# A change to a kernel

A Trainium2 kernel in raw Bass. Each change is traced through the code before it is run; then its result is given, and at the end why.

## The inputs

The reference program's inputs, by name, type and shape:

~~~text
x: float32 [32, 112, 256]
ctx_1024: float32 [32, 375, 256]
mask_BxS2_bk1: bool [32, 375]
L0_attn_q_a: float32 [16, 256, 64]
L0_attn_q_b: float32 [16, 64, 16]
L0_attn_k_a: float32 [16, 256, 64]
L0_attn_k_b: float32 [16, 64, 16]
L0_attn_v_w: float32 [256, 256]
L0_attn_v_b: float32 [256]
L0_attn_o_w: float32 [256, 256]
L0_attn_o_b: float32 [256]
L0_xattn_Wq: float32 [256, 512]
L0_xattn_Wkv: float32 [256, 1024]
L0_xattn_Wo: float32 [512, 256]
L0_xattn_ln_x_g: float32 [256]
L0_xattn_ln_x_b: float32 [256]
L0_xattn_ln_l_g: float32 [256]
L0_xattn_ln_l_b: float32 [256]
L0_xattn_ln_o_g: float32 [256]
L0_xattn_ln_o_b: float32 [256]
L0_ffn_router_w: float32 [256, 8]
L0_ffn_router_b: float32 [8]
L0_ffn_W1: float32 [8, 256, 128]
L0_ffn_b1: float32 [8, 128]
L0_ffn_W2: float32 [8, 128, 256]
L0_ffn_b2: float32 [8, 256]
L1_attn_W_DQ: float32 [256, 64]
L1_attn_W_UQ: float32 [64, 256]
L1_attn_W_QR: float32 [64, 128]
L1_attn_W_DKV: float32 [256, 64]
L1_attn_W_UK: float32 [64, 256]
L1_attn_W_UV: float32 [64, 256]
L1_attn_W_KR: float32 [256, 8]
L1_attn_W_O: float32 [256, 256]
L1_xattn_Wq: float32 [256, 256]
L1_xattn_Wk: float32 [256, 256]
L1_xattn_Wv: float32 [256, 256]
L1_xattn_Wo: float32 [256, 256]
L1_xattn_bo: float32 [256]
L1_ffn_wq: float32 [256, 256]
L1_ffn_wk: float32 [256, 256]
L1_ffn_wv: float32 [256, 256]
L1_ffn_wp: float32 [256, 256]
L1_ffn_wo: float32 [256, 256]
L1_ffn_ln1_g: float32 [256]
L1_ffn_ln1_b: float32 [256]
L1_ffn_ln2_g: float32 [256]
L1_ffn_ln2_b: float32 [256]
L1_ffn_sel_w: float32 [256, 32]
L1_ffn_keys: float32 [32, 256, 128]
L1_ffn_values: float32 [32, 128, 256]
~~~

## The kernel

This version passes the check below. Parts that the changes do not touch are left out, as marked.

~~~python
from contextlib import ExitStack
import numpy as np
import concourse.bass as bass
from concourse import mybir
F32 = mybir.dt.float32
U8 = mybir.dt.uint8
ACT = mybir.ActivationFunctionType
ALU = mybir.AluOpType
AX_X = mybir.AxisListType.X
P = 128
T = 112
D = 256
DC = D // P
H = 16
HD = D // H
SLOT = 32
HS = P // SLOT
HG = H // HS
S2 = 375
CC = 3
CK = S2 // CC
KQ = S2 + T
XH, XD = 8, 64
# ... lines 24 to 27 left out
RPW = RP + 1
EPS = 1e-5
BIG = 1.5e38
CONST = {}
# ... lines 32 to 41 left out
TOKENS = 32 * T
TILES = TOKENS * K1 // P + E1 - 1
PADDED = TILES + 1
REGION = TOKENS
FAR = 1e7
PART = {}
for _name, _width in (("earlier", T), ("upto", E1), ("slot0", E1), ("reply", 4 * K1), ("step", TOKENS // P), ("tile", PADDED), ("limit", TILES)):
# ... lines 49 to 51 left out
def constants():
    c = np.zeros((P, TABLE_W), np.float32)
    def put(name, a):
        at, width = (CONST if name in CONST else PART)[name]
# ... lines 56 to 62 left out
    put("keep0", np.tile(np.where(causal, BIG, -BIG), (1, HS)))
    put("keep1T", np.tile(np.where(causal.T, 80.0, -1e30), (1, HS)))
    inv = (1.0 / np.float32(10000.0) ** (np.arange(0, HD, 2, dtype=np.float32) / np.float32(HD))).astype(np.float32)
    at = np.concatenate([np.arange(S2), np.arange(T)]).astype(np.float32)
    ang = (at[:, None] * inv[None, :]).astype(np.float32)
    put("cosX", np.tile(np.cos(ang).T, (P // 8, 1)))
    put("sinX", np.concatenate([np.tile(-np.sin(ang).T, (8, 1)), np.tile(np.sin(ang).T, (8, 1))]))
# ... lines 70 to 91 left out
    put("slot0", np.tile(np.arange(E1) * REGION + 1, (P, 1)))
    put("reply", np.arange(T)[:, None] * K1 + (np.arange(4)[:, None] * T * K1 + np.arange(K1)[None, :]).reshape(1, -1))
    put("step", np.tile(np.arange(TOKENS // P) * P, (P, 1)))
    put("tile", np.tile(np.arange(PADDED), (P, 1)))
# ... lines 96 to 145 left out
def at_least(eng, sem, n):
    if not isinstance(n, int) or n > 0:
        eng.wait_ge(sem, n)
# ... lines 149 to 170 left out
def decoder(nc, t):
    NB = t["x"].shape[0]
    whole = ExitStack()
    with whole:
# ... lines 175 to 190 left out
        X = sb("residual", [P, NB, D])
        C = sb("constants", [P, CONST_W])
        half = sb("minus_half", [P, 4])
        def const(name, parts=P):
            at, width = CONST[name]
# ... lines 196 to 219 left out
def load_layer0(nc, G, stack, background):
    t, NB = G["t"], G["NB"]
# ... lines 222 to 241 left out
    with ExitStack() as own:
        sbt, psum, sem = G["alloc"](own, "p0")
        low = {n: (sbt(f"{n}a", [P, H // 2, D]), sbt(f"{n}b", [P, H // 2, 2 * HD])) for n in ("q", "k")}
        bank = [psum(f"bank{i}") for i in range(4)]
# ... lines 246 to 273 left out
        def _(pool):
            for n in ("q", "k"):
                pool.memset(low[n][1][:], 0.0).then_inc(low_zeroed, 1)
            pool.memset(G["half"][:], -0.5).then_inc(zeroed, 1)
# ... lines 278 to 285 left out
        def _(pe):
            for i, n in enumerate("qk"):
                pe.wait_ge(loaded[n], 48)
                for c in range(DC):
                    for g in range(H // 2):
                        last = nc.tensor.matmul(bank[2 * i + c][:, g * 2 * HD:(g + 1) * 2 * HD],
                                                low[n][0][:, g, c * P:(c + 1) * P], low[n][1][:, g, :],
                                                start=True, stop=True)
                    last.then_inc(folded, 1)
# ... lines 295 to 307 left out
        self.age = {name: self.NORMALISE if name in normalise or name in self.BANKLESS else
                    self.FINISH + (name in late) if name in ("spread", "project") else self.PREPARE for name in names}
# ... lines 310 to 316 left out
def frames(eng, NB, body, chain=None, ahead=AHEAD, behind=BEHIND, turns=2, unroll=None):
# ... lines 318 to 335 left out
def attention(nc, G, stack, cfg):
    NB, const = G["NB"], G["const"]
    plan = cfg.plan
# ... lines 339 to 357 left out
    scored, scores_free, maxed, tops_ready = sem("scored"), sem("scores_free"), sem("maxed"), sem("tops_ready")
    exped, turned, copied, valued = sem("exped"), sem("turned"), sem("copied"), sem("valued")
# ... lines 360 to 371 left out
    def pieces(part, e, par, s, *more, skip=None):
        for name in plan.steps.get(s, ()):
            age = plan.age[name]
# ... lines 375 to 392 left out
    def _(pe):
        cfg.pe_start(pe)
        def body(e, par):
            for s in range(U):
# ... lines 397 to 400 left out
                if unit(e, s, 2):
                    b, u, n = unit(e, s, 2)
                    pe.wait_ge(exped, n + 1)
# ... lines 404 to 421 left out
    def _(act):
        cfg.act_start(act)
        def body(e, par):
            for s in range(U):
# ... lines 426 to 431 left out
                if unit(e, s, cfg.exp_lag):
# ... lines 433 to 444 left out
                    ins.then_inc(exped, 1)
# ... lines 446 to 454 left out
    def _(dve):
        chain = Chain(dve, dve_chain, once=dve_once)
        cfg.dve_start(dve, chain)
        def body(e, par):
            for s in range(U):
                if unit(e, s, 0):
# ... lines 461 to 468 left out
                    nc.vector.tensor_reduce(top[0:T, u % 2, :], hold if cfg.bounds else bank, AX_X,
                                            ALU.max).then_inc(maxed, 1)
                    dve.wait_ge(maxed, n + 1)
# ... lines 472 to 475 left out
                if s == 1 and not missing(e - 3):
                    b = e - 3
                    dve.wait_ge(exped, (b + 1) * U)
# ... lines 479 to 481 left out
class Flow:
    def __init__(self, banks, steps, bankless=("stats", "scale", "scores", "bound", "exp"), ahead=AHEAD, behind=BEHIND, turns=2, unroll=None):
        self.banks, self.names, self.bankless = banks, [name for name, _ in steps], bankless
        self.ahead, self.behind, self.turns, self.unroll = ahead, behind, turns, unroll
        self.age = dict(steps)
        self.order = [name for name in self.names if name not in bankless]
        self.n = len(self.order)
    def spot_of(self, name, b):
        return self.order.index(name), b + self.age[name]
# ... lines 491 to 493 left out
        self.grouped, self.until, self.NB = grouped, until, NB
# ... lines 495 to 506 left out
def stream(nc, G, stack, cfg):
    NB, plan = G["NB"], cfg.plan
# ... lines 509 to 518 left out
    last = max((NB - 1 + plan.age[name], c) for c, name in enumerate(plan.order))
    def pieces(part, e, par, skip=None):
        for name in plan.names:
            age = plan.age[name]
# ... lines 523 to 554 left out
        self.stats, self.mv = sb(f"stats{tag}", [P, 6]), sb(f"mv{tag}", [P, 2])
        self.var, self.rstd = sb(f"var{tag}", [P, 1]), sb(f"rstd{tag}", [P, 1])
        self.var_ready, self.rstd_ready = sem(f"var_ready{tag}"), sem(f"rstd_ready{tag}")
class Phase:
    pairs = False
    bounds = True
    scale = 1.0
# ... lines 562 to 565 left out
        self.X, self.const = G["X"], G["const"]
        self.NB = G["NB"]
# ... lines 568 to 586 left out
        self.nc.gpsimd.tensor_tensor(n.rstd[0:T, :], n.var[0:T, :], self.G["half"][0:T, 0:1],
                                     ALU.pow).then_inc(n.rstd_ready, 1)
# ... lines 589 to 593 left out
        bank = ring.claim(pe, c, e)
# ... lines 595 to 630 left out
    def ready_all(self, eng, names, b, claimed=None):
        last = {}
# ... lines 633 to 638 left out
        for name in names:
            c, age = self.plan.order.index(name), self.plan.age[name]
# ... lines 641 to 655 left out
        bank = self.ring.claim(pe, c, body)
# ... lines 657 to 662 left out
        bank = self.ring.claim(pe, c, body)
# ... lines 664 to 671 left out
        bank = self.ring.claim(pe, c, body)
# ... lines 673 to 677 left out
        bank = self.ring.take(act, c, body)
        self.ring.freed(self.nc.scalar.activation(dst, src_of(bank), ACT.Copy), c)
class LatentAttention(Phase):
    tag = "x0"
    scale = XD ** -0.5 * XD ** -0.5
    def __init__(self, nc, G, W):
        super().__init__(nc, G, W)
        self.plan = Flow(4, [("s0", 2), ("s1", 2), ("heads0", 3), ("k0", 1), ("k1", 1), ("s2", 2), ("heads1", 3), ("q0", 1),
                             ("n0", 2), ("q1", 1), ("n1", 2), ("f0", 2), ("v0", 1), ("f1", 2), ("f2", 2), ("f3", 2),
                             ("n2", 2), ("stats", 0), ("s3", 2), ("k2", 1), ("v1", 1), ("k3", 1), ("n3", 2), ("v2", 1),
                             ("f4", 2), ("f5", 2), ("again", 0), ("project", 3), ("f6", 2), ("f7", 2), ("scale", 0),
                             ("finish", 3), ("v3", 1), ("ctx0", 0), ("ctx1", 0), ("lat", 0)],
                         bankless=("stats", "again", "scale", "finish", "s0", "s1", "s2", "s3", "n0", "n1", "n2", "n3"))
    def allocate(self, sb, sem):
# ... lines 692 to 715 left out
        self.exped, self.inverse_ready, self.weighted = sem("exped"), sem("inverse_ready"), sem("weighted")
        self.normed_ready, self.power_ready = sem("normed_ready"), sem("power_ready")
    def sync(self, sp):
        def used(before):
            sp.wait_ge(self.ctx_ready, before + 1)
            sp.wait_ge(self.mask_used, before + 1)
# ... lines 722 to 728 left out
    def pool(self, pool, name, b, par, chain):
# ... lines 730 to 732 left out
            self.nc.gpsimd.tensor_tensor(self.crstd[0:CK, :], self.cvar[0:CK, :], self.G["half"][0:CK, 0:CC],
                                         ALU.pow).then_inc(self.crstd_ready, 1)
# ... lines 735 to 738 left out
        elif name in ("n0", "n1", "n2", "n3"):
            m = int(name[1])
            pool.wait_ge(self.exped, b * XH + 2 * m + 2)
# ... lines 742 to 748 left out
    def pe(self, pe, name, b, par, c, body):
# ... lines 750 to 787 left out
        elif name in ("s0", "s1", "s2", "s3"):
# ... lines 789 to 793 left out
            for i in range(2):
                half = slice(XD * i, XD * (i + 1))
                at = 512 * (2 * (m % 2) + i)
# ... lines 797 to 807 left out
        elif name in ("heads0", "heads1"):
            bank = ring.claim(pe, c, body)
            half = int(name[5])
# ... lines 811 to 831 left out
    def act(self, act, name, b, par, c, body):
# ... lines 833 to 844 left out
        elif name in ("q0", "q1"):
            half = slice(2 * int(name[1]), 2 * int(name[1]) + 2)
# ... lines 847 to 859 left out
        elif name in ("s0", "s1", "s2", "s3"):
            m = int(name[1])
            act.wait_ge(self.tops_ready, b * 4 + m + 1)
            for i in range(2):
                u = 2 * m + i
                nc.scalar.activation(self.probs[u % 6][0:T, :], self.held[m % 2][0:T, i, :], ACT.Exp, scale=self.scale,
                                     bias=self.minus_top[0:T, m % 2, i:i + 1],
                                     accum_out=self.sums[par][0:T, u:u + 1]).then_inc(self.exped, 1)
# ... lines 868 to 882 left out
    def dve(self, dve, name, b, par, c, body, chain):
        nc, ring, X = self.nc, self.ring, self.X
# ... lines 885 to 927 left out
        elif name in ("heads0", "heads1"):
            half = int(name[5])
# ... lines 930 to 939 left out
        elif name == "finish":
            project, at = self.plan.spot_of("project", b)
# ... lines 942 to 944 left out
            ring.freed(nc.vector.tensor_scalar(self.out2[0:T, :], bank[0:T, 0:D], n.mv[0:T, 0:1], n.rstd[0:T, :],
                                               ALU.subtract, ALU.mult), project)
            ring.emptied(dve, project, at)
# ... lines 948 to 951 left out
def load_context(W, G, sp, batches, before_reuse=None):
    def load(b, par, before=None):
        if before is not None:
            before_reuse(before)
# ... lines 956 to 968 left out
def loads(b, par):
    if isinstance(b, int):
        return 16 * (b // 2 + 1)
    return (b - par) * 8 + 16
class Streamed(Phase):
    def allocate_end(self, sb, sem):
        self.heads_raw = sb("heads_raw", [P, HG * T])
# ... lines 976 to 978 left out
    def pe_heads(self, pe, b, par, c, body):
        bank = self.ring.claim(pe, c, body)
        pe.wait_ge(self.exped, b + 1)
        for g in range(HG):
# ... lines 983 to 986 left out
    def pe_probs(self, pe, name, b, c, body):
        j = int(name[1])
        bank = self.ring.claim(pe, c, body)
        pe.wait_ge(self.exped, b + 1)
# ... lines 991 to 994 left out
    def pe_paired(self, pe, b, par, c, body):
        bank = self.ring.claim(pe, c, body)
        self.ready_all(pe, ("v", "f0", "f1", "f2", "f3"), b, c)
        for g in range(HG):
# ... lines 999 to 1009 left out
    def pe_back(self, pe, b, c, body):
        bank = self.ring.claim(pe, c, body)
        self.ready(pe, "heads", b)
        for g in range(HG):
# ... lines 1014 to 1017 left out
        bank = self.ring.claim(pe, c, body)
# ... lines 1019 to 1024 left out
    def pe_project(self, pe, b, c, body, wo):
        bank = self.ring.claim(pe, c, body)
        self.ready(pe, "onT", b)
# ... lines 1028 to 1031 left out
    def act_heads(self, act, b, c, body):
        self.reuse(act, "back", b)
        self.copy_out(act, c, body, self.heads_raw[:, :], lambda bank: bank[:, 0:HG * T])
    def act_onT(self, act, b, c, body):
        self.reuse(act, "project", b)
        self.copy_out(act, c, body, self.normedT[:].rearrange("p f t -> p (f t)"), lambda bank: bank[:, 0:DC * T])
    def dve_back(self, dve, b, c, body, chain):
        nc, ring = self.nc, self.ring
        bank = ring.take(dve, c, body)
        out = bank[0:T, :].rearrange("t (h s) -> t h s", s=SLOT)
        chain.link(nc.vector.reciprocal(self.head_sums[0:T, :], out[:, :, HD]))
        self.reuse(dve, "onT", b)
# ... lines 1044 to 1046 left out
        bank = self.ring.take(dve, c, body)
        self.ring.freed(self.nc.vector.tensor_tensor(self.X[0:T, b, :], bank[0:T, 0:D], self.X[0:T, b, :], ALU.add), c)
class CausalAttention(Streamed):
    tag = "a0"
    scale = HD ** -0.5
    def __init__(self, nc, G, W):
        super().__init__(nc, G, W)
        self.plan = Flow(4, [("stats", 0), ("scores", 2), ("f0", 3), ("k", 1), ("bound", 2), ("f1", 3), ("f2", 3), ("scale", 0),
                             ("top", 2), ("f3", 3), ("bias", 0), ("less", 2), ("onT", 4), ("q", 1), ("heads", 3), ("xT", 0),
                             ("v", 1), ("exp", 2), ("back", 3), ("project", 4)],
                         bankless=("stats", "scale", "bias", "scores", "bound", "top", "less", "exp"))
    def allocate(self, sb, sem):
# ... lines 1059 to 1061 left out
        self.xT = [sb(f"xT{i}", [P, DC, T]) for i in range(2)]
# ... lines 1063 to 1070 left out
        self.lessened, self.exped = sem("lessened"), sem("exped")
# ... lines 1072 to 1085 left out
    def pool(self, pool, name, b, par, chain):
        if name == "stats":
            self.norm_power(pool, self.norm, b)
    def pe(self, pe, name, b, par, c, body):
# ... lines 1090 to 1096 left out
        elif name == "scores":
            self.ready_all(pe, ("q", "k"), b)
            at_least(pe, self.bounded, b)
            for f in range(DC):
                for p in range(2):
                    for j in range(HS):
                        rows = slice(SLOT * j, SLOT * (j + 1))
                        at = 512 * j + (2 * f + p) * T
                        ins = nc.tensor.matmul(self.scores[0:T, at:at + T], self.q[par][rows, p, f, :], self.k[par][rows, f, :],
# ... lines 1106 to 1113 left out
        elif name == "onT":
            self.pe_onT(pe, b, c, body)
        elif name == "project":
            if isinstance(b, int) and b == 0:
                self.soon_arrived(pe)
            self.pe_project(pe, b, c, body, W["wo"])
    def act(self, act, name, b, par, c, body):
# ... lines 1121 to 1131 left out
        elif name == "v":
            if isinstance(b, int) and b == 0:
# ... lines 1134 to 1136 left out
        elif name == "exp":
            act.wait_ge(self.lessened, b + 1)
            self.reuse(act, "f3", b)
            nc.scalar.activation(self.probs[0:T, :, :], self.held[0:T, :, :], ACT.Exp, scale=self.scale).then_inc(self.exped, 1)
# ... lines 1141 to 1144 left out
        elif name == "onT":
            bank = ring.take(act, c, body)
            self.reuse(act, "project", b)
            if isinstance(b, int) and b == 0:
# ... lines 1149 to 1153 left out
    def dve(self, dve, name, b, par, c, body, chain):
        nc, ring, X = self.nc, self.ring, self.X
        if name == "stats":
            if isinstance(b, int) and b == AHEAD - 1:
                self.soon_arrived(dve)
            self.norm_stats(self.norm, X[0:T, b, :], chain)
        elif name == "scale":
            self.reuse(dve, "xT", b)
            self.norm_scale(dve, self.norm, b, self.xn[0:T, :], X[0:T, b, :]).then_inc(self.xn_ready, 1)
            if isinstance(b, int) and b == 0:
# ... lines 1164 to 1167 left out
        elif name == "bound":
            dve.wait_ge(self.scored, b + 1)
            at_least(dve, self.exped, b)
# ... lines 1171 to 1183 left out
        elif name == "project":
            dve.wait_ge(self.x_biased, b + 1)
            self.dve_project(dve, b, c, body)
class RotaryAttention(Streamed):
    tag = "a1"
    scale = 24 ** -0.5
    def __init__(self, nc, G, W):
        super().__init__(nc, G, W)
        self.plan = Flow(4, [("stats", 0), ("scores", 2), ("q", 1), ("turnk", 1), ("onT", 4), ("scale", 0), ("heads", 3),
                             ("bound", 2), ("kc", 1), ("xT", 0), ("turnq", 1), ("v", 1), ("c", 0), ("kr", 0), ("exp", 2),
                             ("project", 4), ("back", 3)])
    def allocate(self, sb, sem):
        self.norm = self.allocate_norm(sb, sem)
        self.allocate_end(sb, sem)
        self.xn, self.xT = sb("xn", [P, D]), sb("xT", [P, DC, T])
        self.c, self.kr, self.q_raw = sb("c", [P, T]), sb("kr", [P, T]), sb("q_raw", [P, HG, T])
        self.q_plain, self.q_turned = sb("q_plain", [P, HG, T]), sb("q_turned", [P, HG, T])
        self.kr_plain, self.kr_turned = sb("kr_plain", [P, T]), sb("kr_turned", [P, T])
        self.q = [sb(f"q{i}", [P, HG, T]) for i in range(2)]
        self.k = [sb(f"k{i}", [P, HG, T]) for i in range(2)]
        self.v = [sb(f"v{i}", [P, H, SLOT]) for i in range(2)]
        self.clipped = sb("clipped", [P, HS, HG * T])
        self.probsT = [sb(f"probsT{i}", [P, HS, HG * T]) for i in range(2)]
        self.xn_ready, self.q_ready = sem("xn_ready"), sem("q_ready")
        self.set_up, self.scored, self.clipped_ready, self.exped = sem("set_up"), sem("scored"), sem("clipped_ready"), sem("exped")
# ... lines 1209 to 1212 left out
    def pool(self, pool, name, b, par, chain):
        if name == "stats":
            self.norm_power(pool, self.norm, b)
    def pe(self, pe, name, b, par, c, body):
        nc, ring, W = self.nc, self.ring, self.W
        if name == "scores":
# ... lines 1219 to 1221 left out
            for g in range(HG):
# ... lines 1223 to 1237 left out
        elif name in ("q", "kc"):
# ... lines 1239 to 1241 left out
            for g in range(HG):
# ... lines 1243 to 1257 left out
        elif name == "onT":
# ... lines 1259 to 1265 left out
        elif name == "project":
            self.pe_project(pe, b, c, body, W["ao"])
    def act(self, act, name, b, par, c, body):
# ... lines 1269 to 1274 left out
        elif name == "q":
            self.copy_out(act, c, body, self.q_raw[:].rearrange("p g t -> p (g t)"), lambda bank: bank[:, 0:HG * T])
        elif name == "v":
            if isinstance(b, int) and b == 0:
# ... lines 1279 to 1281 left out
        elif name == "exp":
            act.wait_ge(self.clipped_ready, b + 1)
            self.nc.scalar.activation(self.probsT[par][0:T, :, :], self.clipped[0:T, :, :], ACT.Exp,
                                      scale=self.scale).then_inc(self.exped, 1)
        elif name == "heads":
            self.act_heads(act, b, c, body)
        elif name == "onT":
            self.act_onT(act, b, c, body)
    def dve(self, dve, name, b, par, c, body, chain):
        nc, ring, X, const = self.nc, self.ring, self.X, self.const
        if name == "stats":
            self.norm_stats(self.norm, X[0:T, b, :], chain)
        elif name == "scale":
            self.reuse(dve, "xT", b)
            self.norm_scale(dve, self.norm, b, self.xn[0:T, :], X[0:T, b, :]).then_inc(self.xn_ready, 1)
            if isinstance(b, int) and b == 0:
                for i in range(2):
                    nc.vector.memset(self.v[i][:], 1.0).then_inc(self.set_up, 1)
        elif name == "bound":
            dve.wait_ge(self.scored, b + 1)
            at_least(dve, self.exped, b)
            nc.vector.scalar_tensor_tensor(self.clipped[0:T, :, :],
                                           self.scores[0:T, :].rearrange("t (a c) -> t a c", c=512)[:, :, 0:HG * T], -80.0,
                                           bc(const("keep1T", T), 1, HS), ALU.max, ALU.min).then_inc(self.clipped_ready, 1)
        elif name == "turnq":
            bank = ring.take(dve, c, body)
            chain.link(nc.vector.tensor_tensor(self.q_plain[:], self.q_raw[:], bc(const("cosA"), 1, HG), ALU.mult))
            ring.freed(nc.vector.tensor_tensor(self.q_turned[:], bank[:, 0:HG * T].rearrange("p (g t) -> p g t", g=HG),
                                               bc(const("sinA"), 1, HG), ALU.mult), c)
            ring.emptied(dve, c, body)
            nc.vector.tensor_tensor(self.q[par][:], self.q_turned[:], self.q_plain[:], ALU.add).then_inc(self.q_ready, 1)
        elif name == "turnk":
            bank = ring.take(dve, c, body)
            chain.link(nc.vector.tensor_tensor(self.kr_plain[:, :], self.kr[:, :], const("cosA"), ALU.mult))
            ring.freed(nc.vector.tensor_tensor(self.kr_turned[:, :], bank[:, 0:T], const("sinA"), ALU.mult), c)
            ring.emptied(dve, c, body)
            chain.link(nc.vector.tensor_tensor(self.kr_turned[:, :], self.kr_turned[:, :], self.kr_plain[:, :],
                                               ALU.add))
        elif name == "kc":
            bank = ring.take(dve, c, body)
            ring.freed(nc.vector.tensor_tensor(self.k[par][:], bank[:, 0:HG * T].rearrange("p (g t) -> p g t", g=HG),
                                               bc(self.kr_turned[:, :], 1, HG), ALU.add), c)
        elif name == "back":
            self.dve_back(dve, b, c, body, chain)
        elif name == "project":
            self.dve_project(dve, b, c, body)
class ContextAttention(Streamed):
    tag = "x1"
# ... lines 1330 to 1340 stand in the diff
        self.norm = self.allocate_norm(sb, sem)
        self.allocate_end(sb, sem)
        N = self.plan.turns
        self.ctx = [sb(f"ctx{i}", [P, CC, D]) for i in range(N)]
        self.ctxT = [sb(f"ctxT{i}", [P, DC, S2]) for i in range(N)]
        self.xn, self.xT = sb("xn", [P, D]), sb("xT", [P, DC, T])
        self.kq_raw, self.kq_swapped = sb("kq_raw", [P, DC, KQ]), sb("kq_swapped", [P, DC, KQ])
        self.kq_part, self.kq = sb("kq_part", [P, DC, KQ]), sb("kq", [P, DC, KQ])
        self.slots = [sb(f"slots{i}", [P, HG, KQ]) for i in range(N)]
        self.v = [sb(f"v{i}", [P, CC, H, SLOT]) for i in range(N)]
        self.top, self.top_wide = sb("top", [P, HG, HS]), sb("top_wide", [P, HG, P])
        self.q = sb("q", [P, HG, T])
        self.probsT = sb("probsT", [P, CC, HS, HG * T])
        self.ctx_loaded, self.swapped, self.slotted = sem("ctx_loaded"), sem("swapped"), sem("slotted")
        self.xn_ready, self.x_biased, self.turned, self.set_up = sem("xn_ready"), sem("x_biased"), sem("turned"), sem("set_up")
        self.wide_ready = sem("wide_ready")
        self.scored, self.maxed = [sem(f"scored{i}") for i in range(2)], [sem(f"maxed{i}") for i in range(2)]
        self.flipped_ready, self.exped = sem("flipped_ready"), sem("exped")
        self.place_ready = sem("place_ready")
    def sync(self, sp):
        NB, ctx = self.NB, self.G["t"]["ctx_1024"]
# ... lines 1362 to 1364 left out
        def place(b, par):
            sp.wait_ge(self.place_ready, b + 1)
            for half in range(2):
                self.place_half(sp, half, par)
        def body(e, par):
            N = self.plan.turns
            if not isinstance(e, int) or e + 1 < NB:
                self.ready(sp, "ctx0", e)
                load(e + 1, (par + 1) % N)
            if not isinstance(e, int) or 0 <= e - 1 < NB:
# ... lines 1375 to 1384 left out
    def place_half(self, eng, half, par):
        for r in range(2):
            for a in range(HS):
                src = 64 * half + 8 * (HS * r + a)
                dst = SLOT * a + 8 * half
                eng.dma_start(self.slots[par][dst:dst + 8, r::2, :], self.kq[src:src + 8, :, :]).then_inc(self.slotted, 16)
    def set_up_tiles(self, pool):
        gp = self.nc.gpsimd
        for i in range(self.plan.turns):
            gp.tensor_copy(self.slots[i][:, :, 0:S2], bc(bc(self.const("row16"), 1, HG)[:, :, 0], 2, S2)).then_inc(self.set_up, 1)
# ... lines 1395 to 1397 left out
    def pool(self, pool, name, b, par, chain):
        if name == "stats":
            self.norm_power(pool, self.norm, b)
            if isinstance(b, int) and b == 0:
                self.set_up_tiles(pool)
        elif name == "rope":
            pool.wait_ge(self.turned, b + 1)
            if isinstance(b, int) and b == 0:
                pool.wait_ge(self.set_up, 3 * self.plan.turns + 1)
            if not isinstance(b, int) or b > 2:
                pool.wait_ge(self.flipped_ready, CC * (b - 2))
            pool.sem_inc(self.place_ready, 1)
    def pe(self, pe, name, b, par, c, body):
        nc, ring, W = self.nc, self.ring, self.W
        slots = self.slots[par]
        if name in ("g0", "g1", "g2", "g3", "h0", "h1", "h2", "h3"):
            g, half = int(name[1]), "gh".index(name[0])
            if name == "g0":
                pe.wait_ge(self.slotted, 256 * (b + 1))
                if isinstance(b, int) and b == 0:
                    pe.wait_ge(self.set_up, 3 * self.plan.turns + 1)
            self.bank_free(pe, name, b)
            for a in range(2 * half, 2 * half + 2):
# ... lines 1421 to 1423 left out
            ins.then_inc(self.scored[half], 1)
        elif name == "put":
            bank = ring.claim(pe, c, body)
            pe.wait_ge(self.wide_ready, b + 1)
            for g in range(HG):
# ... lines 1429 to 1431 left out
        elif name[0:2] == "tr":
            i = int(name[2])
            if i == 0:
                self.ready(pe, "put", b)
            self.bank_free(pe, name, b)
            for g in range(HG):
# ... lines 1438 to 1442 left out
        elif name in ("ctx0", "ctx1"):
# ... lines 1444 to 1447 left out
            for i in range(CC):
# ... lines 1449 to 1455 left out
        elif name in ("k0", "k1"):
            bank = ring.claim(pe, c, body)
            g = int(name[1])
            if g == 0:
                self.ready_all(pe, ("ctx0", "ctx1"), b, c)
# ... lines 1461 to 1464 left out
        elif name in ("v0", "v1", "v2"):
            i = int(name[1])
            self.pe_rows(pe, c, body, self.ctxT[par][:, :, i * CK:(i + 1) * CK], W["cv"], CK)
        elif name in ("headsA", "headsB"):
            bank = ring.claim(pe, c, body)
            pe.wait_ge(self.exped, (b + 1) * CC)
            if name == "headsA":
                self.ready_all(pe, ("v0", "v1", "v2"), b, c)
            first = 0 if name == "headsA" else 2
            for g in range(2):
                for i in range(CC):
                    for a in range(HS):
                        h = HS * (first + g) + a
                        ins = nc.tensor.matmul(bank[SLOT * a:SLOT * (a + 1), g * T:(g + 1) * T], self.v[par][0:CK, i, h, :],
                                               self.probsT[0:CK, i, a, (first + g) * T:(first + g + 1) * T],
                                               start=(i == 0), stop=(i == CC - 1))
            ring.filled(ins, c)
        elif name in ("back0", "back1"):
            bank = ring.claim(pe, c, body)
            first = 2 * int(name[4])
            self.ready(pe, "headsB" if first else "headsA", b)
# ... lines 1486 to 1489 left out
        elif name == "onT":
            bank = ring.claim(pe, c, body)
            self.ready_all(pe, ("back0", "back1"), b, c)
# ... lines 1493 to 1497 left out
        elif name == "project":
            self.pe_project(pe, b, c, body, W["co"])
    def act(self, act, name, b, par, c, body):
        if name in ("ctx0", "ctx1"):
# ... lines 1502 to 1507 left out
        elif name in ("k0", "k1"):
            if name == "k0":
                at_least(act, self.turned, b)
            self.copy_out(act, c, body, self.kq_raw[:, int(name[1]), 0:S2], lambda bank: bank[:, 0:S2])
            if name == "k1":
                self.ready_all(act, ("q", "k0", "k1"), b)
                for i in range(2):
                    act.dma_start(self.kq_swapped[64 * i:64 * (i + 1), :, :],
                                  self.kq_raw[64 * (1 - i):64 * (2 - i), :, :]).then_inc(self.swapped, 16)
        elif name in ("v0", "v1", "v2"):
            if isinstance(b, int) and b == 0:
                act.wait_ge(self.set_up, 3 * self.plan.turns + 1)
            self.copy_out(act, c, body, self.v[par][0:CK, int(name[1]), :, 0:HD],
                          lambda bank: bank[0:CK, 0:D].rearrange("t (h d) -> t h d", h=H))
        elif name[0:2] == "tr":
            i = int(name[2])
            act.wait_ge(self.flipped_ready, b * CC + i + 1)
            if i == 0:
                self.reuse(act, "headsB", b)
            self.nc.scalar.activation(self.probsT[0:CK, i, :, :],
                                      self.scores[0:CK, :].rearrange("t (a c) -> t a c", c=512)[:, :, 0:HG * T], ACT.Exp,
                                      scale=self.scale).then_inc(self.exped, 1)
        elif name in ("headsA", "headsB"):
            first = 0 if name == "headsA" else 2
            self.reuse(act, "back1" if first else "back0", b)
            self.copy_out(act, c, body, self.heads_raw[:, first * T:(first + 2) * T], lambda bank: bank[:, 0:2 * T])
# ... lines 1534 to 1549 stand in the diff
            self.norm_stats(self.norm, X[0:T, b, :], chain)
        elif name == "scale":
            self.reuse(dve, "xT", b)
            self.norm_scale(dve, self.norm, b, self.xn[0:T, :], X[0:T, b, :]).then_inc(self.xn_ready, 1)
            nc.vector.tensor_tensor(X[0:T, b, :], X[0:T, b, :], self.W["cb"][0:T, :], ALU.add).then_inc(self.x_biased, 1)
        elif name in ("g0", "g1", "g2", "g3", "h0", "h1", "h2", "h3"):
            g, half = int(name[1]), "gh".index(name[0])
            dve.wait_ge(self.scored[half], b * HG + g + 1)
            nc.vector.tensor_reduce(self.top[0:T, g, 2 * half:2 * half + 2],
                                    self.scores[0:T, 1024 * half:1024 * (half + 1)].rearrange("t (a c) -> t a c", c=512)[:, :, 0:S2],
                                    AX_X, ALU.max).then_inc(self.maxed[half], 1)
            if name == "h3":
                if isinstance(b, int) and b == 0:
                    dve.wait_ge(self.set_up, 3 * self.plan.turns + 1)
                for half in range(2):
                    dve.wait_ge(self.maxed[half], b * HG + HG)
                self.reuse(dve, "put", b)
                wide = self.top_wide[0:T, :, :].rearrange("t g (a s) -> t g a s", s=SLOT)[:, :, :, HD]
                nc.vector.tensor_scalar(wide, self.top[0:T, :, :], -1.0, None, ALU.mult).then_inc(self.wide_ready, 1)
        elif name == "rope":
            self.ready_all(dve, ("q", "k0", "k1"), b)
# ... lines 1571 to 1575 left out
        elif name == "put":
            bank = ring.take(dve, c, body)
            at_least(dve, self.flipped_ready, b * CC)
            ring.freed(nc.vector.tensor_tensor(self.q[:], bank[:, 0:HG * T].rearrange("p (g t) -> p g t", g=HG),
                                               self.slots[par][:, :, S2:KQ], ALU.add), c)
        elif name in ("back0", "back1"):
# ... lines 1582 to 1586 left out
            if k == 0:
                self.reuse(dve, "onT", b)
            ring.freed(nc.vector.tensor_tensor(self.normed[0:T, 8 * k:8 * (k + 1), :], out[:, :, 0:HD], bc(sums, 2, HD),
                                               ALU.mult), c)
        elif name == "project":
            dve.wait_ge(self.x_biased, b + 1)
            self.dve_project(dve, b, c, body)
class Dispatch:
# ... lines 1595 to 1597 left out
    PE = ("gT0", "gT1", "route", "rank")
    ACT = ("gT0", "gT1", "route", "gcopy")
    DVE = ("gstats", "gnorm", "gscale", "choose1", "choose2", "choose3", "tag")
# ... lines 1601 to 1616 left out
        self.xT = [W1[n][:, 0:Q * T] for n in ("aq", "akc")]
# ... lines 1618 to 1621 left out
    def part(self, name, parts=P):
        at, width = PART[name]
        return self.flat["wp"][0:parts, at - CONST_W:at - CONST_W + width]
    def allocate(self, phase, sb, sem):
# ... lines 1626 to 1629 left out
        self.stats, self.mv = sb("gstats", [P, Q, 6]), sb("gmv", [P, Q, 2])
# ... lines 1631 to 1654 left out
    def pool(self, pool, name, b):
        gp = self.nc.gpsimd
        if name == "gpow":
            pool.wait_ge(self.var_ready, b // 4 + 1)
            gp.tensor_tensor(self.rstd[0:T, :], self.var[0:T, :], self.G["half"][0:T, 0:self.Q], ALU.pow).then_inc(self.rstd_ready, 1)
# ... lines 1660 to 1673 left out
        bank = ring.claim(pe, c, 0)
# ... lines 1675 to 1692 left out
            nc.tensor.matmul(bank[0:T, 0:Q * E], self.part("earlier", T), self.more[g % 2][0:T, :, :].rearrange("t q e -> t (q e)"),
                             start=True, stop=False)
# ... lines 1695 to 1716 left out
    def dve(self, dve, name, b, c, chain):
        nc, ring, phase, Q, E, K = self.nc, self.phase.ring, self.phase, self.Q, E1, K1
        S, g = self.G["S2"], b // Q
# ... lines 1720 to 1723 left out
        if name == "gstats":
            phase.ready(dve, "project", b)
            nc.vector.bn_stats(self.stats[0:T, b % Q, :], S[0:T, b, :]).then_inc(self.measured, 1)
        elif name == "gnorm":
            dve.wait_ge(self.measured, b + 1)
            for i in range(Q):
                ins = nc.vector.bn_aggr(self.mv[0:T, i, :], self.stats[0:T, i, :])
# ... lines 1731 to 1788 left out
class RelativeAttention(Streamed):
    tag = "r1"
    scale = HD ** -0.5
    def __init__(self, nc, G, W):
        super().__init__(nc, G, W)
        self.dispatch = G["dispatch"]
        self.plan = Timetable(4, [("stats", 0), ("q", 1), ("scores", 3), ("gs0", 12), ("add", 3), ("scale", 0), ("f0", 4),
                                  ("top", 3), ("k", 1), ("f1", 4), ("gT0", 6), ("f2", 4), ("gT1", 6), ("f3", 4),
                                  ("onT", 5), ("again", 0), ("less", 3), ("gs1", 12), ("route", 6), ("rank", 7),
                                  ("pos0", 1), ("copy0", 1), ("heads", 4), ("project", 5), ("choose1", 6), ("choose2", 7),
# ... lines 1799 to 1801 left out
                                bankless=("stats", "scale", "again", "scores", "add", "top", "less", "exp", "pos0", "pos1", "copy0", "copy1",
                                          "gstats", "gnorm", "gpow", "gscale", "choose1", "choose2", "choose3", "tag", "gcopy",
                                          "gs0", "gs1", "gs2", "gs3"),
                                NB=self.NB, turns=3, behind=5, grouped=Dispatch.GROUPED, until=Dispatch.UNTIL)
    def allocate(self, sb, sem):
# ... lines 1807 to 1811 left out
        self.xn, self.xT = sb("xn", [P, D]), [sb(f"xT{i}", [P, DC, T]) for i in range(N)]
# ... lines 1813 to 1827 left out
        self.topped, self.lessened, self.exped = sem("topped"), sem("lessened"), sem("exped")
# ... lines 1829 to 1855 left out
    def pool(self, pool, name, b, par, chain):
        n, gp = self.norm, self.nc.gpsimd
        if name == "stats":
            self.norm_power(pool, n, b)
            if isinstance(b, int) and b == 0:
# ... lines 1861 to 1868 left out
            gp.tensor_tensor(self.rstd2[0:T, :], self.square[0:T, :], self.G["half"][0:T, 0:1],
# ... lines 1870 to 1879 left out
    def pe(self, pe, name, b, par, c, body):
# ... lines 1881 to 1887 left out
        elif name == "scores":
            self.ready(pe, "k", b)
            pe.wait_ge(self.positioned[1], b + 2 if not isinstance(b, int) else min(b + 2, self.NB))
            at_least(pe, self.added, b)
            for f in range(DC):
                for p in range(2):
                    for j in range(HS):
                        rows = slice(SLOT * j, SLOT * (j + 1))
                        at = 512 * j + (2 * f + p) * T
                        ins = nc.tensor.matmul(self.scores[0:T, at:at + T], self.q[par][rows, p, f, :], self.k[par][rows, f, :],
                                               start=True, stop=True)
            ins.then_inc(self.scored, 1)
        elif name in ("pos0", "pos1"):
# ... lines 1901 to 1907 left out
            for p in range(2):
                for j in range(HS):
                    rows = slice(SLOT * j, SLOT * (j + 1))
                    at = 512 * j + p * RPW
                    ins = nc.tensor.matmul(self.scores[0:T, at:at + RPW], self.q[par][rows, p, f, :], W["pT"][rows, f, :],
# ... lines 1913 to 1920 left out
        elif name == "onT":
            self.pe_onT(pe, b, c, body)
        elif name == "project":
# ... lines 1924 to 1926 left out
    def act(self, act, name, b, par, c, body):
# ... lines 1928 to 1949 left out
        elif name == "exp":
            act.wait_ge(self.lessened, b + 1)
            self.reuse(act, "f3", b)
            nc.scalar.activation(self.probs[0:T, :, :], self.biased[0:T, :, :], ACT.Exp, scale=self.scale).then_inc(self.exped, 1)
# ... lines 1954 to 1962 left out
        nc, ring, X, S = self.nc, self.ring, self.X, self.G["S2"]
# ... lines 1964 to 2002 left out
def layer1_weights(nc, G, stack):
# ... lines 2004 to 2023 left out
    for name, source in (("cq", "x_qT"), ("ck", "x_kT")):
        for f in range(DC):
            for c in range(DC):
                for half in range(2):
                    at = c * P + 64 * half
# ... lines 2029 to 2045 left out
        M.update(b1=sb("b1", [P, E]), b2=sb("b2", [E, D]), rb=sb("rb", [P, E]))
# ... lines 2047 to 2049 left out
        M.update(ln=sb("ln", [P, 2, DC]))
# ... lines 2051 to 2063 left out
def experts(nc, G, M, W1, ahead):
    layer, E = M["layer"], M["E"]
    K = (2, 4)[layer]
    NB, X, const = G["NB"], G["X"], G["const"]
# ... lines 2068 to 2070 left out
    with ExitStack() as stack:
# ... lines 2072 to 2078 left out
        stats, mv = sb("stats", [P, Q, 6]), sb("mv", [P, Q, 2])
        var, rstd = sb("var", [P, Q]), sb("rstd", [P, Q])
        xn = sb("xn", [P, Q, D])
        xT = [sb(f"xT{i}", [P, DC, Q * T]) for i in range(2)]
# ... lines 2083 to 2096 left out
        at = ({0: ["stats"], 1: ["scale"], 2: ["xT0"], 3: ["xT1"], 4: ["route"], 6: ["gates"], 7: ["bias0", "bias1"]},
# ... lines 2098 to 2104 left out
        def last(c):
            return isinstance(c, int) and c == NC - 1
# ... lines 2107 to 2139 left out
                    nc.gpsimd.tensor_tensor(rstd[0:T, :], var[0:T, :], G["half"][0:T, 0:Q],
                                            ALU.pow).then_inc(rstd_ready, 1)
# ... lines 2142 to 2357 left out
def routed_experts(nc, G, layer1, W1):
    t, NB, X, S, const = G["t"], G["NB"], G["X"], G["S2"], G["const"]
# ... lines 2360 to 2366 left out
    with ExitStack() as stack:
# ... lines 2368 to 2371 left out
        xn, xT = sb("xn", [P, Q, D]), sb("xT", [P, DC, Q * T])
        stats = sb("stats", [P, Q, 6])
# ... lines 2374 to 2389 left out
        bank = [psum(f"bank{i}") for i in range(8)]
# ... lines 2391 to 2437 left out
        def _(pool):
# ... lines 2439 to 2442 left out
            def power():
                pool.wait_ge(var_ready, 1)
                nc.gpsimd.tensor_tensor(rstd[0:T, :], var[0:T, :], G["half"][0:T, 0:Q], ALU.pow).then_inc(rstd_ready, 1)
# ... lines 2446 to 2475 left out
            nc.tensor.matmul(bank[3][0:T, 0:Q * E], part("earlier", T), more[0:T, :, :].rearrange("t q e -> t (q e)"),
                             start=True, stop=False)
# ... lines 2478 to 2688 left out
~~~

## The check

Each version is built for the chip and then run in the instruction-level simulator with its race detector on. The run must end, and the outputs must be finite and agree with the reference within bounds. A version can fail by a data race, a semaphore race, a deadlock, NaN or inf, wrong values, a read of memory that it has not written, or a refusal by the build. The simulator fills memory that was never written with NaN and refuses most reads of bytes that still belong to an earlier tile. The race detector takes semaphore waits and drains, with what follows from them, as order. Queue order serves between TensorE's matmuls and transposes, except in the row-tile case below; on another engine it does not order a compute instruction's write after an earlier compute instruction's read, whatever the distance. It also counts as data races, when nothing orders them, two engines on one PSUM bank and 32-partition quadrant, reads included; two matmuls from different row tiles of one tiling mode into one bank and quadrant; and two Pool instructions in which different Q7 cores both read or both write the same 16 partitions, the cores being counted from each operand's start partition. A wait on an engine's compute instruction covers its earlier compute instructions. Most reads of SBUF or PSUM bytes last written under another tensor's name are refused, padding included.

## Change 1, to the kernel above

~~~diff
--- before.py
+++ after.py
@@ -1330,11 +1330,10 @@
     scale = HD ** -0.5
     def __init__(self, nc, G, W):
         super().__init__(nc, G, W)
-        self.plan = Flow(4, [("g0", 3), ("h0", 3), ("headsB", 5), ("g1", 3), ("h1", 3), ("k0", 1), ("stats", 0),
-                             ("tr0", 4), ("v0", 2), ("scale", 0), ("q", 1), ("tr1", 4), ("back0", 5), ("back1", 5),
-                             ("k1", 1), ("g2", 3), ("h2", 3), ("onT", 5), ("ctx0", 0), ("g3", 3), ("ctx1", 0), ("h3", 3),
-                             ("xT", 0), ("v1", 2), ("rope", 1), ("tr2", 4), ("v2", 2), ("put", 3), ("project", 5),
-                             ("headsA", 4)],
+        self.plan = Flow(4, [("g0", 3), ("h0", 3), ("headsB", 5), ("g1", 3), ("h1", 3), ("k0", 1), ("tr0", 4), ("v0", 2),
+                             ("back0", 5), ("q", 1), ("tr1", 4), ("k1", 1), ("stats", 0), ("scale", 0), ("back1", 5),
+                             ("g2", 3), ("ctx0", 0), ("h2", 3), ("onT", 5), ("g3", 3), ("xT", 0), ("h3", 3), ("rope", 1),
+                             ("v1", 2), ("ctx1", 0), ("tr2", 4), ("put", 3), ("v2", 2), ("project", 5), ("headsA", 4)],
                          bankless=("tr0", "tr1", "tr2", "g0", "h0", "g1", "h1", "g2", "h2", "g3", "h3", "rope", "stats", "scale"),
                          ahead=8, behind=5, turns=3, unroll=12)
     def allocate(self, sb, sem):
@@ -1534,16 +1533,18 @@
         elif name == "onT":
             self.act_onT(act, b, c, body)
     def bank_free(self, pe, name, b):
-        if name[0] in "gh":
-            g = int(name[1])
-            at_least(pe, self.maxed["gh".index(name[0])], b * HG + g)
-            at_least(pe, self.exped, (b - 1) * CC + (2 if g > 1 else 0))
-        else:
-            i = int(name[2])
-            at_least(pe, self.exped, b * CC + i)
-            n = (b + 1) * HG + (HG if i == 2 else 2)
-            for half in range(2):
-                pe.wait_ge(self.maxed[half], min(n, self.NB * HG) if isinstance(b, int) else n)
+        plan = self.plan
+        users = [n for n in plan.names if n[0] in "gh" and n[1:].isdigit() or n[0:2] == "tr"]
+        at = users.index(name)
+        def last(kind):
+            k = next(k for k in range(at - 1, at - 1 - len(users), -1) if users[k][0] == kind)
+            return int(users[k][-1]), b + plan.age[name] - plan.age[users[k]] - (k < 0)
+        i, before = last("t")
+        at_least(pe, self.exped, before * CC + i + 1)
+        for half in (range(2) if name[0] == "t" else ("gh".index(name[0]),)):
+            g, before = last("gh"[half])
+            done = before * HG + g + 1
+            at_least(pe, self.maxed[half], min(done, self.NB * HG) if isinstance(b, int) else done)
     def dve(self, dve, name, b, par, c, body, chain):
         nc, ring, X, const = self.nc, self.ring, self.X, self.const
         if name == "stats":
~~~

### Trace

1. Hunk 1 reorders the `Flow` list of `ContextAttention`. Ages, names, `bankless`, `ahead=8, behind=5, turns=3, unroll=12` are unchanged. It touches PE, ACT and DVE program order, ring banks (4) and everything ordered by that list. Hunk 2 rewrites `bank_free`: the waits on `exped` and `maxed[0..1]` that guard the four `scores` banks. No tile, shape or semaphore is added.

2. Does the new `bank_free` parse the list rightly? `users` keeps names with `n[0] in "gh" and n[1:].isdigit()` or `tr`. "headsA"[1:] is not digits, so it stays out. The result is g0 h0 g1 h1 tr0 tr1 g2 h2 g3 h3 tr2, 11 names, in the same relative order as in the old list. `range(at - 1, at - 1 - len(users), -1)` runs from at-1 to at-11, so with at=0 the indices are -1 to -11, all legal in Python. The generator's `k` is its own scope, and the closure `last` does not read `before`. Well formed.

3. Values for g and h, where the age is 3 and tr has 4.
   - g0: the last t is tr2 at k=-1, so before = b+3-4-1 = b-2, and the wait is exped (b-2)*3+3 = 3(b-1). Old: (b-1)*CC+0. The last g is g3 at k=-3: before b-1, done 4(b-1)+4 = 4b. Old: b*HG+0. Equal.
   - h0: tr2 again through k=-1, 3(b-1); h3 at k=-2 gives 4b. Equal.
   - g1: g0 at k=0 gives 4b+1, exped 3(b-1). h1 likewise on half 1.
   - g2: the last t is tr1 at k=5, before b-1, exped 3(b-1)+2; maxed 4b+2. Old: the same pair. g3 and h3: 4b+3 and 3(b-1)+2.

4. Values for tr.
   - tr0: tr2 at k=-1, before b-1, exped 3(b-1)+3 = 3b; g1 and h1 have before b+4-3 = b+1, so maxed 4(b+1)+2. Old: 3b and 4(b+1)+2.
   - tr1: 3b+1 and 4(b+1)+2. tr2: 3b+2 and 4(b+1)+4. All equal to the old.
   - Last trip b=NB-1: 4NB+2 is cut to 4NB by `min(done, self.NB * HG)`, as before. First trip, g0 with b=0: exped -3, dropped by `at_least`.
   - In the dynamic loop `b` is not an int; `(k < 0)` is a bool and thus an int, subtracted from it. Only +, - and * occur, as elsewhere in the code. The rewrite leaves the guard as it was.

5. Does the new order turn a wait towards something later on the list? Positions: headsB 2, k0 5, tr0 6, v0 7, back0 8, q 9, tr1 10, k1 11, stats 12, scale 13, back1 14, g2 15, ctx0 16, onT 18, xT 20, h3 21, rope 22, v1 23, ctx1 24, tr2 25, put 26, v2 27, project 28, headsA 29.
   - Same-step needs: back1 (e-5) needs headsB (e-5): 2 < 14. onT needs back0 and back1: 8, 14 < 18. project needs onT: 18 < 28. headsA needs tr2, both e-4: 25 < 29. put needs h3: 21 < 26. xT needs scale: 13 < 20. `self.ready_all(act, ("q", "k0", "k1"), b)` sits at k1: q 9 and k0 5 precede it.
   - Previous-step needs: k0 on ctx0 and ctx1, q on xT, back0 on headsA, tr0 on put, v on the ctx copies. All satisfied by age. No forward wait here.

6. Pool is the one engine that waits far. `pool.wait_ge(self.flipped_ready, CC * (b - 2))` with b=e-1 asks for 3(e-3), which includes tr2 of batch e-4, at position 25 of the same step, behind rope at 22. Is that a cycle? PE tr2 needs DVE h3 (21) and ACT tr1 (10), neither of which needs Pool's rope of step e. It was behind rope in the old list too. Pool's next task is the power for stats at e+1; DVE scale at e+1 waits for it, and PE reaches position 25 of step e with no DVE work of step e+1. SP's place waits for the same `place_ready`, after `load(e + 1, ...)` is issued. No cycle.

7. WAR on buffers that ACT writes. Queue order does not order these ACT writes after the earlier reads, so here each needs a semaphore path.
   - `kq_raw`: the wait `at_least(act, self.turned, b)` is at k0, and q and k1 write it too; k0 (5) is still before q (9) and k1 (11).
   - `xT` (single): PE q of e-1 at 9 reads it, and ACT's copy at 20 follows PE's xT fill, issued after q. The Trainium skill states that matmuls start and complete in program order, and a wait covers PE's earlier ones.
   - `v[par]`, three deep: v0 of e-2 reuses the tile of e-5, last read by headsB at 2; PE fills v0 at 7.
   - `ctxT[par]`: the copy of e follows PE ctx0 at 16, while the tile of e-3 was last read by v2 in step e-1.
   - `probsT`: tr0 has `self.reuse(act, "headsB", b)`, and headsB (2) precedes tr0 (6). `heads_raw`: headsA reuses back0 at 8 of the same step; headsB reuses back1 of the step before. These close.

8. WAR on DVE and DMA buffers.
   - `q`: put (26) waits `flipped_ready` b*CC, that is tr2 of e-4 at 25.
   - `slots[par]`: the place for e-1 overwrites the tile of e-4 after that `flipped_ready` count; put of e-4 was read before, since PE tr0 waits ready "put".
   - `top`: the next g0 follows PE's put, which waited `wide_ready`.
   - `normed`: back0 has `self.reuse(dve, "onT", b)` for b-1, and back1 comes later.
   - `mv`, `rstd` between scale(e) and stats(e+1): in a middle step PE xT (20) waits for xn, PE h3 (21) follows, and DVE waits `scored`, so scale is covered. In steps 0 to 1 no DVE item lies between scale(0) and stats(1) in either list; the lines of `norm_stats` are left out, and the sequence there is identical.
   - In back0 and back1 the reciprocal lines are left out. The change puts more DVE work between the two, and the next back0 follows PE onT, which waited on both.

9. Ring banks. The banked order is headsB, k0, v0, back0 / q, k1, back1, ctx0 / onT, xT, v1, ctx1 / put, v2, project, headsA: 16 names, a multiple of 4, as before. ctx0 and ctx1 (7, 11) share bank 3; k0 and k1 (1, 5) share bank 1; v0 and v1 (2, 10) share bank 2. Does `ready_all` still cover both? Its `last = {}` suggests one wait per bank, but its body is left out. A later free on a bank implies the earlier, because the next claim of a bank must follow its free to avoid a collision. Which engine empties each is unchanged, and `claim` takes the position `c` from the list.

10. Prologue. `set_up_tiles` runs in Pool's step 0, after the power. ACT v0 at step 2, PE g0 and DVE h3 at step 3 wait `3 * self.plan.turns + 1`. SP waits ctx0 of e and loads e+1 into a third buffer, whose last reader, ctx1 of e-2, precedes PE ctx0 of e. Later ctx1 does not alter that.

11. Weighing. The guard rewrite reproduces every count, and the reorder keeps every producer ahead of its consumer and every WAR under a wait. The riskiest move is q and k1 beside the shared `kq_raw`, closed by `at_least(act, self.turned, b)` at k0, which still comes first. What remains is the unseen ring and `ready_all` bodies. The forecast is a pass.

Verdict before the run: it passes the check (chance of passing: 88 in 100).

### Result

The version passed the check. It also gave the right result on a Trainium2 chip.

## Why change 1 passed

A near version failed with a data race:

~~~text
PsumBankConflict: PSUM bank conflict (core 0): PE WRITE(x1_scores) and the earlier DVE READ(x1_scores) both use PSUM bank 0, partitions 0-31, and nothing orders them: the earlier instruction is DVE instruction #2690 and engine PE is only synchronized with DVE instructions through #2689.
Prior Instruction I-13551 : DVE TensorReduce wait:S[x1_scored0]>=2 out=[dt.float32@x1_top_set+4:[[16, 112], [1, 2]]] in=[dt.float32@x1_scores_set:[[2048, 112], [512, 2], [1, 375]]] op=AluOpType.max axis=AxisListType.X  update:S[x1_maxed0]++1
[cut]
~~~

From that version to this one:

~~~diff
--- before.py
+++ after.py
@@ -1536,15 +1536,14 @@
         plan = self.plan
         users = [n for n in plan.names if n[0] in "gh" and n[1:].isdigit() or n[0:2] == "tr"]
-        halves = ("gh".index(name[0]),) if name[0] in "gh" else (0, 1)
         at = users.index(name)
-        for half in halves:
-            before = next(k for k in range(at - 1, at - 1 - len(users), -1) if users[k][0] in ("gh"[half], "t"))
-            last = users[before]
-            past = b + plan.age[name] - plan.age[last] - (before < 0)
-            if last[0] == "t":
-                at_least(pe, self.exped, past * CC + int(last[2]) + 1)
-            else:
-                done = past * HG + int(last[1]) + 1
-                at_least(pe, self.maxed[half], min(done, self.NB * HG) if isinstance(b, int) else done)
+        def last(kind):
+            k = next(k for k in range(at - 1, at - 1 - len(users), -1) if users[k][0] == kind)
+            return int(users[k][-1]), b + plan.age[name] - plan.age[users[k]] - (k < 0)
+        i, before = last("t")
+        at_least(pe, self.exped, before * CC + i + 1)
+        for half in (range(2) if name[0] == "t" else ("gh".index(name[0]),)):
+            g, before = last("gh"[half])
+            done = before * HG + g + 1
+            at_least(pe, self.maxed[half], min(done, self.NB * HG) if isinstance(b, int) else done)
     def dve(self, dve, name, b, par, c, body, chain):
         nc, ring, X, const = self.nc, self.ring, self.X, self.const
~~~

The place most easily broken is the start, where batch b-1 does not exist. The `users` order is g0 h0 g1 h1 tr0 tr1 g2 h2 g3 h3 tr2, so tr1 stands just before g2.

The near version kept only the nearest earlier user, g or t. For g2 that is tr1 of batch b-1: `past * CC + int(last[2]) + 1` gives 3(b-1)+2, which is -1 at b=0, and `at_least` drops it. No `maxed` wait remains.

The message fits. The DVE read waits `S[x1_scored0]>=2` and writes `x1_top_set+4`, which is g1 of batch 0. The PE write is not named; likely it is g2 of batch 0.

The passing version looks up both kinds. `g, before = last("gh"[half])` finds g1, `done` is 4b+2, and g2 of batch 0 waits for `maxed[0]` at 2. These counts equal the old ones for all 11 names.

In steady state the near version was covered indirectly: tr0 of b-1 waited for both g1 and h1 of b before its scores reached exp.

The deciding rule is the check's: two engines on one PSUM bank and quadrant need an order. The PSUM skill page calls this a hardware error too. The passing version also gave the right result on a chip. The near version on a chip: not run.

The trace in hindsight. The forecast was right. Steps 3 and 4 decided it: all wait counts equal the old ones, and a recount agrees, g2 included (exped 3(b-1)+2, maxed 4b+2). Step 4 tried only g0 at b=0; the sharper case is g2 at b=0, where exped drops out and `maxed` alone guards. Step 11 ranked `kq_raw` as riskiest, while the near version shows the scores banks to be the delicate place. Step 9 guessed at `ready_all` from `last = {}`, and steps 7 and 8 rested partly on left-out ACT, `norm_stats` and reciprocal lines. The pass settles those doubts for the simulator run; the chip gave the right result in its own run.

To carry over. When guards on shared PSUM banks are derived from a rotating list of users, evaluate them at the first batch, where a wait on a missing earlier batch falls to zero or below and is dropped; the wait on the other engine's last read must still stand by itself.
